# A change to a kernel

A Trainium2 kernel in raw Bass. Each change is traced through the code before it is run; then its result is given, and at the end why.

## The inputs

From the reference program:

~~~python
kernel_name = 'mk_xattn_ffn_d1_seqx_r4_0ca18f'
~~~

The reference program's inputs, by name, type and shape:

~~~text
x: float32 [16, 128, 1024]
ctx_4096: float32 [16, 128, 1024]
L0_xattn_Wq: float32 [512, 128]
L0_xattn_Wk: float32 [512, 128]
L0_xattn_Wv: float32 [512, 128]
L0_xattn_Wo: float32 [128, 512]
L0_xattn_bo: float32 [128]
L0_xattn_g: float32 [1, 128, 1]
L0_ffn_Wq: float32 [64, 1024]
L0_ffn_Wr: float32 [48, 64]
L0_ffn_aux_keys: float32 [256, 64]
L0_ffn_aux_values: float32 [256, 1024]
L0_ffn_Wvd: float32 [64, 1024]
L0_ffn_Wvu: float32 [1024, 64]
L0_ffn_Wu1: float32 [256, 1024]
L0_ffn_bu1: float32 [256]
L0_ffn_Wu2: float32 [1, 256]
L0_ffn_bu2: float32 [1]
L0_ffn_gate_w1: float32 []
L0_ffn_gate_bias: float32 []
L0_ffn_log_rel: float32 [256]
~~~

## The kernel

This version passes the check below. Parts that the changes do not touch are left out, as marked.

~~~python
import concourse.bass as bass
from concourse import mybir
from contextlib import ExitStack
F32 = mybir.dt.float32
F32R = mybir.dt.float32r
ALU = mybir.AluOpType
ACT = mybir.ActivationFunctionType
AX = mybir.AxisListType.X
P = 128
B = 16
C = 128
N = 1024
H, DH = 8, 64
HD = H * DH
T = HD // P
J = N // P
HALF = N // 2
PAIR = 2 * H
EARLY = 8
YB = 4
HX = 3
BY_VECTOR = 4
BLK = 32
QUAD = P // BLK
MOVED = 16 * QUAD * QUAD
BY_BLOCKS = (0, 1)
BY_PE = tuple(i for i in range(4) if i not in BY_BLOCKS)
OUT_ORDER = BY_PE + BY_BLOCKS
RESIDUAL_BY_VECTOR = B - 3
LN_EPS = 1e-5
NORM_FLOOR = 1e-24
BOT, RDIM, NSLOT, TOPK, VB = 64, 48, 256, 8, 64
UH = N // 4
UQ = UH + BOT
NEG = -3.0e38
TAU_LOW, TAU_HIGH, EARLY_EXIT = 0.5, 2.0, 0.05
def wait(engine, sem, value):
    if value > 0:
        engine.wait_ge(sem, value)
def place(h):
    return (h % 2) * (H // 2) + h // 2
def turned_by_pe(b, i):
    return len(BY_PE) * b + sum(t <= i for t in BY_PE)
def attention_ffn_kernel(nc, x, x_cols, ctx_rows, ctx_cols, WqT_raw, WkT_raw, Wv_rows, WoT_rows, bo_row, g_row, Wuq_cols,
# ... lines 45 to 47 left out
    with ctx:
        def sb(name, shape, dt=F32, scope=ctx):
            return scope.enter_context(nc.sbuf_tensor(name, shape, dt))
        def sem(name):
            return ctx.enter_context(nc.semaphore(name))
        X = sb("x_all", [P, B, N])
# ... lines 54 to 60 left out
        VV = sb("VV", [P, NSLOT // P, P])
# ... lines 62 to 105 left out
        U = sb("U", [P, H, C], scope=att)
        att.close()
        q_turned = nc.dram_tensor("q_turned", (2, P, QUAD, T * P), F32, kind="Internal").ap()
        o_turned = nc.dram_tensor("o_turned", (B, P, N), F32, kind="Internal").ap()
# ... lines 110 to 121 left out
        Wuq_in = sb("Wuq_in", [P, J, UQ], scope=ffn)
# ... lines 123 to 160 left out
        def ps(name, shape):
            return ctx.enter_context(nc.psum_tensor(name, shape, F32))
# ... lines 163 to 168 left out
        def k_psum(b, i):
            return q_slot if b == 0 and i % 2 else k_slot
        def unit_psum(b):
            return k_slot[:, b % 2 * HALF:(b % 2 + 1) * HALF]
        def early_step(b, i):
            return 4 * (b - B - 1) + i
# ... lines 175 to 177 left out
        def score_psum(b):
            return turn[:, b * HALF:(b + 1) * HALF] if b < 2 else small[b % 2]
        def query_psum(b):
            return q_slot[:, b % 2 * HALF:b % 2 * HALF + P]
        def last_parts(b):
            return [slice(0, HALF), slice(HALF, N)] if b == B - 1 else [slice(0, N)]
        logtotal_psum = gm[:, HALF - 1:HALF]
        colsum_psum = k_slot[:, HALF:HALF + UQ]
# ... lines 186 to 229 left out
        k_moved = [sem(f"k_moved{k}") for k in range(2)]
# ... lines 231 to 237 left out
        q_prod = sem("q_prod")
# ... lines 239 to 283 left out
        colsum_prod = sem("colsum_prod")
        wuq_centred = sem("wuq_centred")
# ... lines 286 to 320 left out
        PERIODS = B + 3
        TABLES, FFN_DMAS = 3, 4
        def has(b):
            return 0 <= b < B
        def moved(b):
            return MOVED * b - MOVED // 2 if b else 0
        @block.sync
        def _(sp):
            def load_ctx(b):
                wait(sp, ctx_hi_done, b)
                wait(sp, ctx_lo_done, b)
                sp.dma_start(ctx_in[:, :], ctx_rows[b]).then_inc(ctx_loaded, 16)
            def load_ctxT(b):
                wait(sp, g_prod, 2 * (b - 1))
                sp.dma_start(ctxT[:, b % 2, :, :], ctx_cols[b]).then_inc(ctxT_in[b % 2], 16)
            def load_x(b):
                sp.dma_start(X[:, b, :], x[b]).then_inc(x_in[b % 2], 16)
            def move_k(b, half):
                sp.wait_ge(k_T, 4 * b + 2 * half + 2)
                wait(sp, g_prod, 2 * (b - 1) + half + 1)
                for q in range(QUAD):
                    for a in range(QUAD // 2 if b == 0 or (b, half) == (B - 1, 1) else QUAD):
                        sp.dma_start(ekT[q * BLK:(q + 1) * BLK, 2 * half:2 * half + 2, a, :],
                                     kt[a * BLK:(a + 1) * BLK, 2 * half:2 * half + 2,
                                        q * J * BLK:(q + 1) * J * BLK]).then_inc(k_moved[half], 16)
            def q_out(b):
                sp.wait_ge(q_blocks, 2 * b + 2)
                wait(sp, q_back, 16 * QUAD * (b - 1))
                sp.dma_start(q_turned[b % 2].rearrange("p q x -> p (q x)"),
                             qt[:, :, :].rearrange("p i x -> p (i x)")).then_inc(q_written, 16)
            def load_hx(n):
                wait(sp, hT_lo_done, n - HX + 1)
                sp.dma_start(hx[:, n % HX, :], x_cols[n]).then_inc(hx_in[n % HX], 16)
            def load_ho(n):
                wait(sp, h_added, n - 1)
                sp.wait_ge(o_stored[n % 2], 16 * (n // 2 + 1))
                sp.dma_start(ho[:, n % 2, :], o_turned[n]).then_inc(ho_in[n % 2], 16)
            def ffn_tables():
                sp.wait_ge(wuq_lo, 1)
                sp.dma_start(bu1[:, :], bu1_row.broadcast_to([P, UH])).then_inc(bu1_in, 16)
                sp.wait_ge(q_prod, 4 * B)
                load_ho(1)
                load_hx(2)
                sp.wait_ge(q_prod, 4 * B)
                sp.wait_ge(g_prod, 2 * B)
                sp.wait_ge(m_prod, B)
                for src, dst in ((Wu2_row.broadcast_to([P, UH]), Wu2[:, :]),
                                 (bu2_row.broadcast_to([P, 1]), bu2[:, :]),
                                 (gate_w_row.broadcast_to([P, 1]), gate_w[:, :]),
                                 (gate_b_row.broadcast_to([P, 1]), gate_b[:, :])):
                    sp.dma_start(dst, src).then_inc(ffn_in, 16)
                sp.dma_start(WvuT_in[:, :], WvuT_raw).then_inc(wvu_in, 16)
            sp.dma_start(WkT_in, WkT_raw).then_inc(k_weights_in, 16)
            load_ctx(0)
            load_x(0)
            sp.dma_start(WqT_in, WqT_raw).then_inc(q_weights_in, 16)
            sp.dma_start(Wv_in, Wv_rows).then_inc(head_weights_in, 16)
            sp.dma_start(WoT_in, WoT_rows).then_inc(head_weights_in, 16)
            load_ctxT(0)
            load_ctx(1)
            load_x(1)
            sp.dma_start(ident[:, :], identity).then_inc(ident_in, 16)
            sp.dma_start(bo_bc[:, :], bo_row.broadcast_to([P, C])).then_inc(side_in, 16)
            sp.dma_start(g_bc[:, :], g_row.broadcast_to([P, C])).then_inc(side_in, 16)
            load_ctxT(1)
            for b in range(B + 1):
                if 2 <= b + 1 < B:
                    load_x(b + 1)
                if 2 <= b < B:
                    load_ctxT(b)
                if has(b):
                    move_k(b, 0)
                if b == B:
                    for half in range(2):
                        sp.wait_ge(k_moved[half], moved(B))
                    load_hx(0)
                    load_ho(0)
                    load_hx(1)
                if has(b - 1):
                    q_out(b - 1)
                if 2 <= b + 2 < B:
                    load_ctx(b + 2)
                if has(b):
                    move_k(b, 1)
                if b == B:
                    ffn_tables()
            for n in range(2, B):
                if n > 2:
                    load_hx(n)
                load_ho(n)
            for b in range(B - BY_VECTOR):
                sp.wait_ge(y_ready, b + 1)
                sp.dma_start(out[b], y_out[:, b % YB, :]).then_inc(out_stored[b % YB], 16)
            parts = 0
# ... lines 415 to 422 left out
        def _(pe):
            def product(dst, lhs, rhs):
                nc.tensor.matmul(dst, lhs[0], rhs[0], start=True, stop=False)
                nc.tensor.matmul(dst, lhs[1], rhs[0], start=False, stop=False)
                return nc.tensor.matmul(dst, lhs[0], rhs[1], start=False, stop=True)
            def k_tile(b, i):
                pe.wait_ge(ctx_lo_done, b + 1)
                wait(pe, k_exp, 4 * b + i - (4 * b + i <= 4))
                for n in range(2):
                    cols = slice(n * HALF, (n + 1) * HALF)
                    last = product(k_psum(b, i)[:, cols], [w[:, i * P:(i + 1) * P] for w in WkT],
                                   [ctx_hi[:, b % 2, cols], ctx_lo[:, b % 2, cols]])
                last.then_inc(k_prod, 1)
            def q_pair(b, i):
                pe.wait_ge(x_split, b + 1)
                wait(pe, q_sub, 4 * b + i)
                for n in range(2):
                    rows = slice((2 * i + n) * P, (2 * i + n + 1) * P)
                    last = product(q_slot[:, n * HALF:(n + 1) * HALF],
                                   [xn_hi[:, b % 2, rows], xn_lo[:, b % 2, rows]], [w[:, :] for w in WqT])
                last.then_inc(q_prod, 1)
            def q_turn(b, i):
                pe.wait_ge(q_mul, 4 * b + i + 1)
                for t in range(T):
                    for n in range(2):
                        last = nc.tensor.transpose(turn[:, (2 * t + n) * P:(2 * t + n + 1) * P],
                                                   qs_sb[:, i % 2, n * HALF + t * P:n * HALF + (t + 1) * P],
                                                   ident[:, :])
                last.then_inc(q_T, 1)
            def g_part(b, half, js):
                if js[0] == 0:
                    pe.wait_ge(k_moved[half], moved(b + 1))
                    if b == 0:
                        pe.wait_ge(k_moved_first[half], MOVED // 2)
# ... lines 457 to 465 left out
            def m_product(b):
                pe.wait_ge(g_copied, b + 1)
                for h in range(H):
                    r = DH * (h % 2)
                    last = nc.tensor.matmul(gm[r:r + DH, (h // 2) * C:(h // 2 + 1) * C],
                                            g_sb[:, h * DH:(h + 1) * DH], U[:, place(h), :], start=True, stop=True)
                last.then_inc(m_prod, 1)
# ... lines 473 to 493 left out
            def o_turn(b):
                pe.wait_ge(o_final, b + 1)
                for j in range(J):
                    if j // 2 in BY_BLOCKS:
                        cols = turn[:, 0:QUAD * P].rearrange("p (m a x) -> p a m x", m=QUAD, a=QUAD)[:, j, :, :]
                    else:
                        cols = turn[:, j * P:(j + 1) * P]
                    last = nc.tensor.transpose(cols, o_sb[:, b % 2, j, :], ident[:, :])
                last.then_inc(o_T, 1)
            def head_products():
                pe.wait_ge(head_weights_in, 16 * 2)
                for h in range(H):
                    r = DH * (h % 2)
                    last = nc.tensor.matmul(turn[:, place(h) * C:(place(h) + 1) * C], Wv_in[r:r + DH, h // 2, :],
                                            WoT_in[r:r + DH, h // 2, :], start=True, stop=True)
                last.then_inc(u_prod, 1)
            def value_products(s):
                pe.wait_ge(values_in, 16 * 2)
                for j in range(J):
                    last = nc.tensor.matmul(ob[:, s * VB:(s + 1) * VB], valuesT[:, j, s * P:(s + 1) * P],
                                            WvdT[:, j, :], start=(j == 0), stop=(j == J - 1))
                last.then_inc(vv_prod, 1)
            def router_product():
                pe.wait_ge(table_in, 16 * TABLES)
                nc.tensor.matmul(ob[0:RDIM, NSLOT:2 * NSLOT], WrT, keysT, start=True, stop=True).then_inc(rk_prod, 1)
            def score_product():
                pe.wait_ge(vv_copied, 1)
                pe.wait_ge(rk_copied, 1)
                nc.tensor.matmul(ob[0:BOT, 0:NSLOT], Wr_in, rkT, start=True, stop=True).then_inc(b1_prod, 1)
            def column_sums():
                pe.wait_ge(k_exp, 4 * B)
                pe.wait_ge(wuq_in, 16)
                for j in range(J):
                    last = nc.tensor.matmul(colsum_psum, ones[:, :], Wuq_in[:, j, :], start=(j == 0), stop=(j == J - 1))
                last.then_inc(colsum_prod, 1)
            def hidden_products(b, k):
                pe.wait_ge(hT_hi_done, b + 1)
# ... lines 531 to 539 left out
            def query_transpose(b, k):
                if b == 0:
                    pe.wait_ge(q_sub, 4 * B)
                    pe.wait_ge(query_ones, 1)
                pe.wait_ge(rows_copied, b + 1)
                wait(pe, query_done, b - 1)
                nc.tensor.transpose(query_psum(b), q_rows[:, k, :], ident[:, :]).then_inc(rows_T, 1)
            def score(b):
                pe.wait_ge(query_done, b + 1)
                if b >= 4:
                    pe.wait_ge(masked, b - 1)
                nc.tensor.matmul(score_psum(b), query[:, b, :], scoreB[:, :], start=True, stop=True).then_inc(scores, 1)
            def hidden_step(b):
                if b == 0:
                    pe.wait_ge(wuq_hi, 1)
                    pe.wait_ge(wuq_lo, 1)
                if b == EARLY + 5:
                    pe.wait_ge(logsum_done, 1)
                    pe.wait_ge(mt_copied, B)
                    nc.tensor.matmul(logtotal_psum, ones[:, :], logsum[:, :], start=True, stop=True).then_inc(logtotal, 1)
                if b < B:
                    hidden_products(b, b % 2)
                if b > 0:
                    query_transpose(b - 1, (b - 1) % 2)
                if b == B - 2:
                    pe.wait_ge(log_rel_in, 16 * 2)
                    pe.wait_ge(x1_done, B)
                    for n in range(2):
                        score(n)
                if b == B - 1:
                    pe.wait_ge(normv_step, 1)
                    pe.wait_ge(o_copied, 2 * B)
                    for n in range(2, 4):
                        score(n)
            used = []
            def take_turn(user, b, i=0):
                if used:
                    copied, n = used.pop()
                    pe.wait_ge(copied, n)
                if user is q_turn:
                    used.append((q_copied, turned_by_pe(b, i)))
                elif b < RESIDUAL_BY_VECTOR:
                    used.append((o_back, b + 1))
                else:
                    used.append((x1_done, b + 1))
            pe.wait_ge(k_weights, 2)
            for b in range(PERIODS):
                p, o, e = b - 1, b - 2, b - 3
                for i in range(4):
                    if has(b):
                        k_tile(b, i)
                    if b == 1 and i == 0:
                        value_products(0)
                    if b == 1 and i == 1:
                        value_products(1)
                        router_product()
                    qb, qi = (p, i - 2) if i >= 2 else (o, i + 2)
                    if has(qb) and qi in BY_PE:
                        if qb == 0 and qi == BY_PE[0]:
                            pe.wait_ge(u_done, 1)
                            pe.wait_ge(ident_in, 16)
                        take_turn(q_turn, qb, qi)
                        q_turn(qb, qi)
                    if has(p):
                        if p == 0 and i == 0:
                            pe.wait_ge(q_weights, 2)
                            pe.wait_ge(k_exp, 4)
# ... lines 607 to 611 left out
                        if i == 3:
                            m_product(p)
                    if b == B + 1 and i > 0:
                        hidden_step(early_step(b, i))
                    if has(o):
                        o_pair(o, i)
                    if has(p) and i == 2:
                        g_part(p, 1, range(0, 8))
                    if has(e) and i == 2:
                        take_turn(o_turn, e)
                        o_turn(e)
                    if b == 0 and i == 3:
                        head_products()
                    if b == 1 and i == 2:
                        score_product()
                    if b == B and i == 1:
                        column_sums()
                    if early_step(b, i) >= 0 and (b > B + 1 or i == 0):
                        hidden_step(early_step(b, i))
            for b in range(EARLY, B + 1):
                hidden_step(b)
            def w_transpose(b, k):
                pe.wait_ge(w_done, b + 1)
                wait(pe, wT_copied, b)
                for s in range(NSLOT // P):
                    last = nc.tensor.transpose(w_psum[:, s * C:(s + 1) * C], w_sb[:, k, s * P:(s + 1) * P],
                                               ident[:, :])
                last.then_inc(w_T, 1)
            def z_product(b, k):
                pe.wait_ge(wT_copied, b + 1)
                if b == 0:
                    pe.wait_ge(masked, 2)
                wait(pe, z_split, b)
                for s in range(NSLOT // P):
                    last = nc.tensor.matmul(z_psum, VV[:, s, :], wT[:, k, s, :], start=(s == 0),
                                            stop=(s == NSLOT // P - 1))
                last.then_inc(z_prod, 1)
# ... lines 649 to 674 left out
        def _(act):
            def ctx_high(b):
                act.wait_ge(ctx_loaded, 16 * (b + 1))
                wait(act, k_prod, 4 * (b - 1))
                nc.scalar.copy(ctx_hi[:, b % 2, :], ctx_in[:, :]).then_inc(ctx_hi_done, 1)
            def x_layernorm(b):
                act.wait_ge(x_rstd, b + 1)
                act.wait_ge(x_nb, b + 1)
                wait(act, x_split, b)
                nc.scalar.activation(xn[:, :], X[:, b, :], ACT.Identity, bias=nb[:, :],
                                     scale=rstd[:, :]).then_inc(x_norm, 1)
            def x_high(b):
                act.wait_ge(x_norm, b + 1)
                wait(act, q_prod, 4 * (b - 1))
                nc.scalar.copy(xn_hi[:, b % 2, :], xn[:, :]).then_inc(x_hi, 1)
            def k_exponential(b, i):
                act.wait_ge(k_max, 4 * b + i + 1)
                wait(act, k_T, 4 * b + i - 1)
                wait(act, krec_done, b - 1)
                nc.scalar.activation(ek[:, i % 2, :], k_psum(b, i)[:, :], ACT.Exp, bias=nkm[:, i:i + 1],
                                     accum_out=ksum[:, b % 2, i:i + 1]).then_inc(k_exp, 1)
            def g_copy(b):
                act.wait_ge(g_prod, 2 * (b + 1))
                wait(act, m_prod, b)
                nc.scalar.copy(g_sb[:, :], gm[:, :]).then_inc(g_copied, 1)
            def q_exponential(b, i):
                act.wait_ge(q_sub, 4 * b + i + 1)
                nc.scalar.activation(qs_sb[:, i % 2, :], qs_sb[:, i % 2, :], ACT.Exp).then_inc(q_exp, 1)
            def q_copy(b, i):
                act.wait_ge(q_T, turned_by_pe(b, i))
                wait(act, o_prod, 4 * (b - 1) + OUT_ORDER.index(i) + 1)
                nc.scalar.copy(q_hd[:, i, :], turn[:, :]).then_inc(q_copied, 1)
            def q_in(b):
# ... lines 708 to 713 left out
                for q in range(QUAD):
                    nc.scalar.dma_start(q_hd[q * BLK:(q + 1) * BLK, 0:2, :].rearrange("r i (a x) -> r (i a) x", a=2),
                                 q_turned[b % 2, :, q, :].rearrange("(a r) x -> r a x", a=QUAD)).then_inc(q_back, 16)
            def move_last():
                act.wait_ge(k_T, 4 * B)
                act.wait_ge(g_prod, 2 * (B - 1))
                for q in range(QUAD):
                    for a in range(QUAD // 2, QUAD):
                        nc.scalar.dma_start(ekT[q * BLK:(q + 1) * BLK, 2:4, a, :],
                                            kt[a * BLK:(a + 1) * BLK, 2:4, q * J * BLK:(q + 1) * J * BLK]).then_inc(k_moved[1], 16)
            def o_copy(b, half):
                act.wait_ge(o_prod, 4 * b + 2 * (half + 1))
# ... lines 726 to 733 left out
            def o_square(b, half):
                act.wait_ge(o_copied, 2 * b + half + 1)
                wait(act, rn_pow, b)
                wait(act, l2_sum, 2 * b + half)
                first = 2 * OUT_ORDER[2 * half]
                for j in range(first, first + 4):
                    last = nc.scalar.activation(junk[:, j % 4, :], o_sb[:, b % 2, j, :], ACT.Square,
                                                accum_out=l2[:, j:j + 1])
                last.then_inc(l2_sum, 1)
            def o_scale(b):
                act.wait_ge(o_T, b + 1)
                act.wait_ge(o_stored[b % 2], 16 * (b // 2 + 1))
                wait(act, nm2_done, b - 1)
                nc.scalar.activation(o_sb[:, b % 2, :, :].rearrange("p j c -> p (j c)"), turn[:, :], ACT.Copy,
                                     accum_out=osum[:, b % 2:b % 2 + 1]).then_inc(o_back, 1)
            def o_store(b):
                act.wait_ge(o_final, b + 1)
                nc.scalar.dma_start(o_turned[b], o_sb[:, b % 2, :, :].rearrange("p j c -> p (j c)")).then_inc(
                    o_stored[b % 2], 16)
            def square_sum(b):
                act.wait_ge(x1_done, b + 1)
                act.wait_ge(nm2_done, b + 1)
                wait(act, ve2_done, b)
                nc.scalar.activation(o_sb[:, b % 2, :, :].rearrange("p j c -> p (j c)"), X[:, b, :], ACT.Square,
                                     bias=nm2[:, b % 2:b % 2 + 1], accum_out=ssq[:, :]).then_inc(ssq_done, 1)
            def mt_scale(b):
                act.wait_ge(m_prod, b + 1)
                act.wait_ge(krec_done, b + 1)
                wait(act, o_prod, 4 * (b - 1))
                for t in range(T):
                    last = nc.scalar.mul(mt_sb[:, b % 2, t, :], gm[:, t * C:(t + 1) * C], krec[:, t:t + 1])
                last.then_inc(mt_copied, 1)
            def hidden_sum(b):
                act.wait_ge(nb2_done, b + 1)
                act.wait_ge(one_rstd2_done, b + 1)
                nc.scalar.activation(X[:, b, :], X[:, b, :], ACT.Identity, bias=nb2[:, b, :],
                                     scale=one_rstd2[:, b, :]).then_inc(y_done, 1)
            def hT_high(b, k):
                act.wait_ge(h_added, b + 1)
                wait(act, units_prod, b - 1)
                nc.scalar.copy(hT[0][:, k, :, :], hx[:, b % HX, :].rearrange("p (j c) -> p j c", j=J)).then_inc(hT_hi_done, 1)
            def unit_gelu(b, k):
                act.wait_ge(units_biased, b + 1)
                nc.scalar.activation(units[:, k, :], units[:, k, :], ACT.Gelu_apprx_tanh).then_inc(gelu_done, 1)
            def unit_sum(b, k):
                act.wait_ge(gelu_weighted, b + 1)
                nc.scalar.activation(units[:, k, :], units[:, k, :], ACT.Identity,
                                     accum_out=learned[:, b, :]).then_inc(learned_done, 1)
            def hidden_step(b):
                if b + 1 < B:
                    hT_high(b + 1, (b + 1) % 2)
                if has(b - 1):
                    unit_gelu(b - 1, (b - 1) % 2)
                if has(b):
                    hidden_sum(b)
                if b == EARLY + 3:
                    act.wait_ge(varh_step, 2)
                    nc.scalar.activation(logv[:, :], varh[:, :], ACT.Ln, bias=ones[:, 0:1]).then_inc(logv_done, 1)
                if 0 < b < B:
                    unit_sum(b - 1, (b - 1) % 2)
# ... lines 794 to 806 left out
            for b in range(PERIODS):
                p, o, e = b - 1, b - 2, b - 3
                for i in range(4):
                    if i == 0 and has(o):
                        mt_scale(o)
                    if b == B + 1 and i == 0:
                        act.wait_ge(q_prod, 4 * B)
                        hT_high(0, 0)
                    if i == 0 and has(e):
                        o_copy(e, 1)
                    if i == 2 and has(o):
                        o_copy(o, 0)
                    if i == 1 and has(o):
                        q_in(o)
                    qb, qi = (p, i - 1) if i else (o, 3)
                    if has(qb):
                        q_exponential(qb, qi)
                    qb, qi = (p, i - 2) if i >= 2 else (o, i + 2)
                    if has(qb) and qi in BY_PE:
                        q_copy(qb, qi)
                    if b == B and i == 0:
                        act.wait_ge(k_prod, 4 * B)
                        act.wait_ge(ctx_lo_done, B)
                        nc.scalar.dma_start(Wuq_in[:, :, :], Wuq_cols).then_inc(wuq_in, 16)
                    if b == B and i == 0:
                        move_last()
                    if 0 < b < B:
                        k_exponential(b, i)
                    if i == 1 and 0 < b and has(b + 1):
                        ctx_high(b + 1)
                    if i == 0 and has(e):
                        o_square(e, 1)
                    if i == 3 and has(o):
                        o_square(o, 0)
                    if i == 3 and 0 <= e < RESIDUAL_BY_VECTOR:
                        o_scale(e)
                    if i == 1 and 0 < b < B:
                        x_layernorm(b)
                    if i == 1 and 0 <= e - 1 < RESIDUAL_BY_VECTOR:
                        square_sum(e - 1)
                    if b == B and i == 3:
                        act.wait_ge(wuq_centred, 1)
                        nc.scalar.copy(WuqT[0][:, :, :], Wuq_in[:, :, :]).then_inc(wuq_hi, 1)
                    if i == 2:
                        if has(e):
                            o_store(e)
                        if has(p):
                            g_copy(p)
                        if 0 < b < B:
                            x_high(b)
                    if b == 1 and i == 0:
                        act.wait_ge(u_prod, 1)
                        nc.scalar.mul(U[:, :, :].rearrange("p h c -> p (h c)"), turn[:, :],
                                      float(DH) ** -0.5).then_inc(u_done, 1)
                    if b == 1 and i == 1:
                        act.wait_ge(vv_prod, NSLOT // P)
# ... lines 863 to 878 left out
            def softmax_exp(b, k):
                act.wait_ge(logits_ready, b + 1)
                wait(act, w_T, b - 1)
                nc.scalar.activation(w_sb[:, k, :], logits[:, k, :], ACT.Exp, bias=nlmax[:, k:k + 1],
                                     accum_out=wsum[:, b, :]).then_inc(w_done, 1)
            def wT_copy(b, k):
                act.wait_ge(w_T, b + 1)
                wait(act, z_prod, b - 1)
                nc.scalar.copy(wT[:, k, :, :].rearrange("p s c -> p (s c)"), w_psum).then_inc(wT_copied, 1)
            def zT_copy(b, k):
                act.wait_ge(z_prod, b + 1)
                wait(act, f_prod, b - 1)
                nc.scalar.copy(zT[:, k, :], z_psum).then_inc(z_copied, 1)
            def f_scale(b, k):
                act.wait_ge(oscale_done, b // 2 + 1)
                act.wait_ge(f_prod, b + 1)
                wait(act, out_stored[b % YB], 16 * (b // YB))
                nc.scalar.mul(y_out[:, b % YB, :], slot[k][:, :], oscale[:, b, :]).then_inc(f_scaled, 1)
# ... lines 897 to 916 left out
        def _(pool):
            def ctx_low(b):
                pool.wait_ge(ctx_hi_done, b + 1)
                nc.gpsimd.tensor_tensor(ctx_lo[:, b % 2, :], ctx_in[:, :], ctx_hi[:, b % 2, :].bitcast(F32),
                                        ALU.subtract).then_inc(ctx_lo_done, 1)
            def rstd_pow(b):
                pool.wait_ge(x_mv, b + 1)
                wait(pool, x_norm, b)
                nc.gpsimd.tensor_scalar(ve[:, :], mv1[:, b, 1:2], LN_EPS, None, ALU.add).then_inc(x_ve, 1)
                pool.wait_ge(x_ve, b + 1)
                nc.gpsimd.tensor_tensor(rstd[:, :], ve[:, :], half_neg[:, 0:1], ALU.pow).then_inc(x_rstd, 1)
                if b > 0:
                    pool.wait_ge(x_rstd, b + 1)
                    nc.gpsimd.tensor_tensor(mr[:, :], mv1[:, b, 0:1], rstd[:, :], ALU.mult).then_inc(x_mr, 1)
                    pool.wait_ge(x_mr, b)
                    nc.gpsimd.tensor_scalar(nb[:, :], mr[:, :], -1.0, None, ALU.mult).then_inc(x_nb, 1)
            def x_low(b):
                pool.wait_ge(x_hi, b + 1)
                nc.gpsimd.tensor_tensor(xn_lo[:, b % 2, :], xn[:, :], xn_hi[:, b % 2, :].bitcast(F32),
                                        ALU.subtract).then_inc(x_split, 1)
            def q_scale(b, i):
                pool.wait_ge(q_rec, 4 * b + i + 1)
                e = qs_sb[:, i % 2, :].rearrange("p (m d) -> p m d", d=DH)
                nc.gpsimd.tensor_tensor(e, e, qrec[:, i % 2, :].unsqueeze(2).broadcast_to([P, PAIR, DH]),
                                        ALU.mult).then_inc(q_mul, 1)
            def mt_bias(b):
                pool.wait_ge(mt_copied, b + 1)
                pool.wait_ge(bo_halved, 1)
                nc.gpsimd.tensor_tensor(mt_sb[:, b % 2, 0, :], mt_sb[:, b % 2, 0, :], bo_bc[:, :],
                                        ALU.add).then_inc(mt_biased, 1)
            def norm_scale(b):
                pool.wait_ge(l2_sum, 2 * (b + 1))
                nc.gpsimd.tensor_scalar(l2c[:, :], l2[:, :], NORM_FLOOR, None, ALU.max).then_inc(l2_clamped, 1)
                pool.wait_ge(l2_clamped, b + 1)
                nc.gpsimd.tensor_tensor(rn[:, :], l2c[:, :], half_neg[:, 0:J], ALU.pow).then_inc(rn_pow, 1)
                pool.wait_ge(rn_pow, b + 1)
                nc.gpsimd.tensor_tensor(o_sb[:, b % 2, :, :], o_sb[:, b % 2, :, :],
                                        rn[:, :].unsqueeze(2).broadcast_to([P, J, C]), ALU.mult).then_inc(o_scaled, 1)
                pool.wait_ge(o_scaled, b + 1)
                pool.wait_ge(g_scaled, 1)
                nc.gpsimd.tensor_tensor(o_sb[:, b % 2, :, :], o_sb[:, b % 2, :, :],
                                        g_bc[:, :].unsqueeze(1).broadcast_to([P, J, C]), ALU.mult).then_inc(o_final, 1)
            def residual(b):
                pool.wait_ge(o_back, b + 1)
                nc.gpsimd.tensor_tensor(X[:, b, :], X[:, b, :], o_sb[:, b % 2, :, :].rearrange("p j c -> p (j c)"),
                                        ALU.add).then_inc(x1_done, 1)
                nc.gpsimd.tensor_scalar(mv2[:, b, 0:1], osum[:, b % 2:b % 2 + 1], 1.0 / N, mv1[:, b, 0:1], ALU.mult,
                                        ALU.add).then_inc(mean2_done, 1)
                pool.wait_ge(mean2_done, b + 1)
                wait(pool, ssq_done, b - 1)
                nc.gpsimd.tensor_scalar(nm2[:, b % 2:b % 2 + 1], mv2[:, b, 0:1], -1.0, None,
                                        ALU.mult).then_inc(nm2_done, 1)
            def rstd2_pow(b):
                if b < RESIDUAL_BY_VECTOR:
                    pool.wait_ge(ssq_done, b + 1)
                    nc.gpsimd.tensor_scalar(mv2[:, b, 1:2], ssq[:, :], 1.0 / N, None, ALU.mult).then_inc(mv2_done, 1)
                pool.wait_ge(mv2_done, b + 1)
                nc.gpsimd.tensor_scalar(ve2[:, :], mv2[:, b, 1:2], LN_EPS, None, ALU.add).then_inc(ve2_done, 1)
                pool.wait_ge(ve2_done, b + 1)
                nc.gpsimd.tensor_tensor(rstd2[:, b, :], ve2[:, :], half_neg[:, 0:1], ALU.pow).then_inc(rstd2_done, 1)
                pool.wait_ge(rstd2_done, b + 1)
                nc.gpsimd.tensor_tensor(mr2[:, :], mv2[:, b, 0:1], rstd2[:, b, :], ALU.mult).then_inc(mr2_done, 1)
                pool.wait_ge(mr2_done, b + 1)
                nc.gpsimd.tensor_scalar(nb2[:, b, :], mr2[:, :], -1.0, None, ALU.mult).then_inc(nb2_done, 1)
                nc.gpsimd.tensor_scalar(one_rstd2[:, b, :], rstd2[:, b, :], 1.0, None, ALU.add).then_inc(one_rstd2_done, 1)
            def h_add(b):
                pool.wait_ge(hx_in[b % HX], 16 * (b // HX + 1))
                pool.wait_ge(ho_in[b % 2], 16 * (b // 2 + 1))
                nc.gpsimd.tensor_tensor(hx[:, b % HX, :], hx[:, b % HX, :], ho[:, b % 2, :], ALU.add).then_inc(h_added, 1)
            nc.gpsimd.memset(half_neg[:, :], -0.5).then_inc(consts, 1)
            nc.gpsimd.memset(ones[:, :], 1.0).then_inc(consts, 1)
# ... lines 988 to 990 left out
            def move_k(half):
                pool.wait_ge(k_T, 2 * half + 2)
                for q in range(QUAD):
                    for a in range(QUAD // 2, QUAD):
                        nc.gpsimd.dma_start(ekT[q * BLK:(q + 1) * BLK, 2 * half:2 * half + 2, a, :],
                                            kt[a * BLK:(a + 1) * BLK, 2 * half:2 * half + 2,
                                               q * J * BLK:(q + 1) * J * BLK]).then_inc(k_moved_first[half], 16)
# ... lines 998 to 1009 left out
            for b in range(PERIODS):
                p, o, e = b - 1, b - 2, b - 3
                for i in range(4):
# ... lines 1013 to 1016 left out
                    if i == 3 and 0 < b < B:
                        x_low(b)
                    qb, qi = (p, i - 1) if i else (o, 3)
                    if has(qb):
                        q_scale(qb, qi)
                    if i == 2 and b > 0 and has(b + 1):
                        ctx_low(b + 1)
                    if i == 0 and 0 < b < B:
                        rstd_pow(b)
                    if i == 2 and has(e - 1) and e - 1 >= RESIDUAL_BY_VECTOR:
                        rstd2_pow(e - 1)
                    if i == 3 and 0 <= e - 1 < RESIDUAL_BY_VECTOR:
                        rstd2_pow(e - 1)
                    if i == 1 and has(e):
                        norm_scale(e)
                    if b == B and i == 3:
                        for half in range(2):
                            pool.wait_ge(k_moved[half], moved(B))
                        h_add(0)
                    if b == B + 1 and i == 0:
                        h_add(1)
                    if early_step(b, i) == 0:
                        pool.wait_ge(q_prod, 4 * B)
                        nc.gpsimd.memset(q_rows[:, :, BOT:P], 1.0).then_inc(query_ones, 1)
                    if early_step(b, i) >= 0:
                        h_add(early_step(b, i) + 2)
            rstd2_pow(B - 1)
            def output_scale(b):
                pool.wait_ge(wrec_done, b // 2 + 1)
                pool.wait_ge(gate_done, 1)
                nc.gpsimd.tensor_tensor(oscale[:, b:b + 2, :], wrec[:, b:b + 2, :], gate[:, b:b + 2, :],
                                        ALU.mult).then_inc(oscale_done, 1)
            for b in range(EARLY, B):
                if b + 2 < B:
# ... lines 1051 to 1056 left out
            for b in range(B - BY_VECTOR):
# ... lines 1058 to 1061 left out
                nc.gpsimd.tensor_tensor(y_out[:, b % YB, :], y_out[:, b % YB, :], X[:, b, :],
                                        ALU.add).then_inc(y_ready, 1)
            output_scale(B - 2)
        @block.vector
        def _(dve):
            V = nc.vector
            def x_statistics(b):
                dve.wait_ge(x_in[b % 2], 16 * (b // 2 + 1))
                for s in range(2):
                    V.bn_stats(st1[:, 6 * s:6 * s + 6], X[:, b, s * HALF:(s + 1) * HALF]).then_inc(x_stats, 1)
                dve.wait_ge(x_stats, 2 * (b + 1))
                wait(dve, x_nb, b)
                wait(dve, x_rstd, b)
                V.bn_aggr(mv1[:, b, :], st1[:, :]).then_inc(x_mv, 1)
            def x_bias():
                dve.wait_ge(x_rstd, 1)
                V.scalar_tensor_tensor(nb[:, :], mv1[:, 0, 0:1], -1.0, rstd[:, :], ALU.mult,
                                       ALU.mult).then_inc(x_nb, 1)
            def k_maximum(b, i):
                dve.wait_ge(k_prod, 4 * b + i + 1)
                V.tensor_reduce(nkm[:, i:i + 1], k_psum(b, i)[:, :], AX, ALU.max, negate=True).then_inc(k_max, 1)
            def k_turn(b, i):
                dve.wait_ge(k_exp, 4 * b + i + 1)
                wait(dve, k_moved[i // 2], moved(b))
                if b == 1:
                    dve.wait_ge(k_moved_first[i // 2], MOVED // 2)
                V.transpose(kt[:, i, :], ek[:, i % 2, :]).then_inc(k_T, 1)
            def k_scale(b):
                dve.wait_ge(k_exp, 4 * (b + 1))
                wait(dve, mt_copied, b)
                V.reciprocal(krec[:, :], ksum[:, b % 2, :]).then_inc(krec_done, 1)
            def q_shift(b, i):
                n = 4 * b + i
                q = q_slot[:, :].rearrange("p (m d) -> p m d", d=DH)
                dve.wait_ge(q_prod, n + 1)
                wait(dve, q_sub, n)
                V.tensor_reduce(qm[:, :], q, AX, ALU.max).then_inc(q_max, 1)
# ... lines 1099 to 1103 left out
                V.tensor_tensor(qs_sb[:, i % 2, :].rearrange("p (m d) -> p m d", d=DH), q,
                                qm[:, :].unsqueeze(2).broadcast_to([P, PAIR, DH]), ALU.subtract).then_inc(q_sub, 1)
            def q_reciprocal(b, i):
                n = 4 * b + i
                dve.wait_ge(q_exp, n + 1)
                wait(dve, q_rec, n)
                V.tensor_reduce(qsum[:, :], qs_sb[:, i % 2, :].rearrange("p (m d) -> p m d", d=DH), AX,
                                ALU.add).then_inc(q_sum, 1)
                dve.wait_ge(q_sum, n + 1)
                wait(dve, q_mul, n - 1)
                V.reciprocal(qrec[:, i % 2, :], qsum[:, :]).then_inc(q_rec, 1)
# ... lines 1115 to 1123 left out
            def residual(b):
                dve.wait_ge(o_T, b + 1)
                dve.wait_ge(x1_done, b)
                V.tensor_tensor(X[:, b, :], turn[:, :], X[:, b, :], ALU.add).then_inc(x1_done, 1)
            def statistics(b):
                dve.wait_ge(x1_done, b + 1)
                wait(dve, mv2_done, b)
                for s in range(2):
                    V.bn_stats(st2[:, 6 * s:6 * s + 6], X[:, b, s * HALF:(s + 1) * HALF]).then_inc(stats2, 1)
                dve.wait_ge(stats2, 2 * (b - RESIDUAL_BY_VECTOR + 1))
                V.bn_aggr(mv2[:, b, :], st2[:, :]).then_inc(mv2_done, 1)
            def hT_low(b, k):
                dve.wait_ge(hT_hi_done, b + 1)
                wait(dve, units_prod, b - 1)
                V.tensor_tensor(hT[1][:, k, :, :], hx[:, b % HX, :].rearrange("p (j c) -> p j c", j=J),
                                hT[0][:, k, :, :].bitcast(F32), ALU.subtract).then_inc(hT_lo_done, 1)
            def unit_bias(b, k):
                dve.wait_ge(units_prod, b + 1)
                if b == 0:
                    dve.wait_ge(bu1_in, 16)
                dve.wait_ge(rstd2_done, b + 1)
                wait(dve, learned_done, b - 1)
                V.scalar_tensor_tensor(units[:, k, :], unit_psum(b)[:, 0:UH], rstd2[:, b, :], bu1[:, :],
                                       ALU.mult, ALU.add).then_inc(units_biased, 1)
            def query_rows(b, k):
                wait(dve, rows_T, b - 1)
                V.tensor_scalar_mul(q_rows[:, k, 0:BOT], unit_psum(b)[:, UH:UQ], rstd2[:, b, :]).then_inc(rows_copied, 1)
            def query_copy(b, k):
                dve.wait_ge(rows_T, b + 1)
                V.tensor_copy(query[:, b, :], query_psum(b)).then_inc(query_done, 1)
            def unit_weights(b, k):
                dve.wait_ge(gelu_done, b + 1)
                V.tensor_tensor(units[:, k, :], units[:, k, :], Wu2[:, :], ALU.mult).then_inc(gelu_weighted, 1)
# ... lines 1157 to 1165 left out
            def gate_argument():
                dve.wait_ge(normv_step, 4)
                dve.wait_ge(gate_tanh, 1)
                V.scalar_tensor_tensor(gb[:, :], ga[:, :], 1.25, normv[:, :], ALU.mult, ALU.add).then_inc(gate_step, 1)
                dve.wait_ge(gate_step, 1)
                V.tensor_scalar(ga[:, :], gb[:, :], 0.0, 5.0, ALU.max, ALU.min).then_inc(gate_step, 1)
                dve.wait_ge(gate_step, 2)
                V.tensor_scalar(gb[:, :], ga[:, :], -TAU_LOW, 1.0 / (TAU_HIGH - TAU_LOW), ALU.add,
                                ALU.mult).then_inc(gate_step, 1)
                dve.wait_ge(gate_step, 3)
                V.tensor_scalar(ga[:, :], gb[:, :], 0.0, 1.0, ALU.max, ALU.min).then_inc(gate_arg, 1)
            def gate_value():
                dve.wait_ge(gate_tanh, 2)
                V.tensor_scalar(ga[:, :], gb[:, :], 0.5, 0.5, ALU.mult, ALU.add).then_inc(gate_step, 1)
                dve.wait_ge(gate_step, 4)
                V.scalar_tensor_tensor(gate[:, :, 0], ga[:, :], EARLY_EXIT, ga[:, :], ALU.is_ge,
                                       ALU.mult).then_inc(gate_done, 1)
            def top_max(b):
                dve.wait_ge(scores, b + 1)
                V.max(top8[:, b % 2, :], score_psum(b)[:, 0:NSLOT]).then_inc(top_step, 1)
            def top_replace(b):
                dve.wait_ge(top_step, 2 * b + 1)
                wait(dve, outside_done, b)
                V.match_replace(replaced[:, :], top8[:, b % 2, :], score_psum(b)[:, 0:NSLOT], NEG).then_inc(top_step, 1)
            def top_mask(b):
                dve.wait_ge(top_step, 2 * b + 2)
                wait(dve, masked, b)
                V.tensor_tensor(outside[:, :], replaced[:, :], score_psum(b)[:, 0:NSLOT],
                                ALU.is_equal).then_inc(outside_done, 1)
            def top_logits(b):
                dve.wait_ge(outside_done, b + 1)
                wait(dve, w_done, b - 1)
                V.scalar_tensor_tensor(logits[:, b % 2, :], outside[:, :], NEG, score_psum(b)[:, NSLOT:2 * NSLOT],
                                       ALU.mult, ALU.add).then_inc(masked, 1)
            def logit_max(b):
                dve.wait_ge(masked, b + 1)
                V.tensor_reduce(nlmax[:, b % 2:b % 2 + 1], logits[:, b % 2, :], AX, ALU.max,
                                negate=True).then_inc(logits_ready, 1)
            def weight_reciprocal(b):
                dve.wait_ge(w_done, b + 2)
                V.reciprocal(wrec[:, b:b + 2, :], wsum[:, b:b + 2, :]).then_inc(wrec_done, 1)
            def z_low(b, k):
                dve.wait_ge(z_copied, b + 1)
                V.tensor_tensor(zT[VB:P, k, :], z_psum[VB:P, :], zT[VB:P, k, :].bitcast(F32),
                                ALU.subtract).then_inc(z_split, 1)
            def finish(b, k):
                dve.wait_ge(oscale_done, b // 2 + 1)
                dve.wait_ge(f_prod, b + 1)
                dve.wait_ge(y_done, b + 1)
                wait(dve, out_stored[b % YB], 16 * (b // YB))
                for cols in last_parts(b):
                    V.scalar_tensor_tensor(y_out[:, b % YB, cols], slot[k][:, cols], oscale[:, b, :], X[:, b, cols],
                                           ALU.mult, ALU.add).then_inc(y_last, 1)
            def hidden_step(b):
                if b == 1:
                    dve.wait_ge(ffn_in, 16 * FFN_DMAS)
                if b == 0:
                    for half in range(2):
                        dve.wait_ge(k_moved[half], moved(B))
                if b + 1 < B:
                    hT_low(b + 1, (b + 1) % 2)
                if b == B - 1:
                    top_max(0)
                    top_replace(0)
                    top_mask(0)
                    top_max(1)
                    top_logits(0)
                if b == B:
                    top_replace(1)
                    top_mask(1)
                    top_logits(1)
                if has(b - 1):
                    unit_weights(b - 1, (b - 1) % 2)
                if b == B - 1:
                    logit_max(0)
                if b == B:
                    logit_max(1)
                    top_max(2)
                if b < B:
                    unit_bias(b, b % 2)
                    query_rows(b, b % 2)
                if has(b - 1):
                    query_copy(b - 1, (b - 1) % 2)
            def weights_low(weights, raw, done):
                dve.wait_ge(done, 1)
                V.tensor_tensor(weights[1][:, :], raw, weights[0][:, :].bitcast(F32), ALU.subtract).then_inc(done, 1)
            weights_low(WkT, WkT_in, k_weights)
            dve.wait_ge(ctx_hi_done, 1)
            V.tensor_tensor(ctx_lo[:, 0, :], ctx_in[:, :], ctx_hi[:, 0, :].bitcast(F32),
                            ALU.subtract).then_inc(ctx_lo_done, 1)
            x_statistics(0)
            weights_low(WqT, WqT_in, q_weights)
            x_bias()
            k_maximum(0, 0)
            for i in range(1, 4):
                k_maximum(0, i)
                k_turn(0, i - 1)
            for b in range(PERIODS):
                p, o, e = b - 1, b - 2, b - 3
                for i in range(4):
                    kb, ki = (b, i - 1) if i else (p, 3)
                    if has(kb) and b > 0:
                        k_turn(kb, ki)
                    if b == B + 1 and i == 0:
                        hT_low(0, 0)
                    if 0 < b < B:
                        k_maximum(b, i)
                    qb, qi = (p, i - 1) if i else (o, 3)
                    if has(qb):
                        q_reciprocal(qb, qi)
                    if i == 0 and 0 < b < B:
                        x_statistics(b)
                    if i == 1:
                        if has(p):
                            k_scale(p)
                    qb, qi = (p, i - 2) if i >= 2 else (o, i + 2)
                    if has(qb) and qi in BY_BLOCKS:
                        q_block_turn(qb, qi)
                    if has(p):
                        q_shift(p, i)
                    if i == 3 and has(e) and e >= RESIDUAL_BY_VECTOR:
                        residual(e)
                    if i == 1 and has(e - 1) and e - 1 >= RESIDUAL_BY_VECTOR:
                        statistics(e - 1)
                    if b == 0 and i == 3:
                        dve.wait_ge(side_in, 16 * 2)
                        V.tensor_scalar_mul(bo_bc[:, :], bo_bc[:, :], 0.5).then_inc(bo_halved, 1)
                        V.tensor_scalar_mul(g_bc[:, :], g_bc[:, :], float(C) ** 0.5).then_inc(g_scaled, 1)
                    if b == B and i == 2:
                        dve.wait_ge(colsum_prod, 1)
                        V.scalar_tensor_tensor(Wuq_in[:, :, :], colsum_psum.unsqueeze(1).broadcast_to([P, J, UQ]), -1.0 / N,
                                               Wuq_in[:, :, :], ALU.mult, ALU.add).then_inc(wuq_centred, 1)
                    if b == B and i == 3:
                        dve.wait_ge(k_T, 4 * B)
                        dve.wait_ge(wuq_hi, 1)
                        V.tensor_tensor(WuqT[1][:, :, :], Wuq_in[:, :, :], WuqT[0][:, :, :].bitcast(F32),
                                        ALU.subtract).then_inc(wuq_lo, 1)
                    if early_step(b, i) >= 0:
                        hidden_step(early_step(b, i))
            statistics(B - 1)
            for n, src in enumerate((bu2, gate_w, gate_b)):
                last = V.tensor_scalar_mul(half3[:, n:n + 1], src[:, :], 0.5)
            last.then_inc(half3_done, 1)
            dve.wait_ge(rstd2_done, B)
            V.tensor_tensor(varh[:, :], mv2[:, :, 1], rstd2[:, :, 0], ALU.mult).then_inc(varh_step, 1)
            dve.wait_ge(varh_step, 1)
            V.tensor_tensor(varh[:, :], varh[:, :], rstd2[:, :, 0], ALU.mult).then_inc(varh_step, 1)
            for b in range(EARLY, B + 1):
                if b == EARLY + 1:
# ... lines 1315 to 1344 left out
INPUTS = ["x", "ctx_4096", "L0_xattn_Wq", "L0_xattn_Wk", "L0_xattn_Wv", "L0_xattn_Wo", "L0_xattn_bo", "L0_xattn_g",
# ... lines 1346 to 1350 left out
    def tiles(m):
        return m.reshape(-1, P, m.shape[1]).transpose(1, 0, 2)
    def row(name):
        return a[name].reshape(1, -1)
# ... lines 1355 to 1384 left out
def kernel(**inputs):
# ... lines 1386 to 1390 left out
    aps = {n: nc.dram_tensor(n, a.shape, mybir.dt.from_np(a.dtype), kind="ExternalInput").ap()
           for n, a in arrays.items()}
    out = nc.dram_tensor("out", (B, C, N), F32, kind="ExternalOutput").ap()
# ... lines 1394 to 1397 left out
~~~

## The check

Each version is built for the chip and then run in the instruction-level simulator with its race detector on. The run must end, and the outputs must be finite and agree with the reference within bounds. A version can fail by a data race, a semaphore race, a deadlock, NaN or inf, wrong values, a read of memory that it has not written, or a refusal by the build. The simulator fills memory that was never written with NaN and refuses most reads of bytes that still belong to an earlier tile.

## Change 1, to the kernel above

~~~diff
--- before.py
+++ after.py
@@ -359,9 +359,6 @@
                 sp.wait_ge(wuq_lo, 1)
                 sp.dma_start(bu1[:, :], bu1_row.broadcast_to([P, UH])).then_inc(bu1_in, 16)
                 sp.wait_ge(q_prod, 4 * B)
-                load_ho(1)
-                load_hx(2)
-                sp.wait_ge(q_prod, 4 * B)
                 sp.wait_ge(g_prod, 2 * B)
                 sp.wait_ge(m_prod, B)
                 for src, dst in ((Wu2_row.broadcast_to([P, UH]), Wu2[:, :]),
@@ -396,6 +393,9 @@
                     load_hx(0)
                     load_ho(0)
                     load_hx(1)
+                    sp.wait_ge(q_prod, 4 * B)
+                    load_ho(1)
+                    load_hx(2)
                 if has(b - 1):
                     q_out(b - 1)
                 if 2 <= b + 2 < B:
@@ -588,6 +588,8 @@
                 for i in range(4):
                     if has(b):
                         k_tile(b, i)
+                    if b == B and i == 1:
+                        column_sums()
                     if b == 1 and i == 0:
                         value_products(0)
                     if b == 1 and i == 1:
@@ -624,8 +626,6 @@
                         head_products()
                     if b == 1 and i == 2:
                         score_product()
-                    if b == B and i == 1:
-                        column_sums()
                     if early_step(b, i) >= 0 and (b > B + 1 or i == 0):
                         hidden_step(early_step(b, i))
             for b in range(EARLY, B + 1):
@@ -825,13 +825,13 @@
                     if has(qb) and qi in BY_PE:
                         q_copy(qb, qi)
                     if b == B and i == 0:
+                        move_last()
+                    if 0 < b < B:
+                        k_exponential(b, i)
+                    if b == B - 1 and i == 3:
                         act.wait_ge(k_prod, 4 * B)
                         act.wait_ge(ctx_lo_done, B)
                         nc.scalar.dma_start(Wuq_in[:, :, :], Wuq_cols).then_inc(wuq_in, 16)
-                    if b == B and i == 0:
-                        move_last()
-                    if 0 < b < B:
-                        k_exponential(b, i)
                     if i == 1 and 0 < b and has(b + 1):
                         ctx_high(b + 1)
                     if i == 0 and has(e):
@@ -844,7 +844,7 @@
                         x_layernorm(b)
                     if i == 1 and 0 <= e - 1 < RESIDUAL_BY_VECTOR:
                         square_sum(e - 1)
-                    if b == B and i == 3:
+                    if b == B and i == 1:
                         act.wait_ge(wuq_centred, 1)
                         nc.scalar.copy(WuqT[0][:, :, :], Wuq_in[:, :, :]).then_inc(wuq_hi, 1)
                     if i == 2:
@@ -1029,9 +1029,8 @@
                         rstd2_pow(e - 1)
                     if i == 1 and has(e):
                         norm_scale(e)
-                    if b == B and i == 3:
-                        for half in range(2):
-                            pool.wait_ge(k_moved[half], moved(B))
+                        h_add(0)
+                    if b == B and i == 2:
                         h_add(0)
                     if b == B + 1 and i == 0:
                         h_add(1)
@@ -1266,6 +1265,10 @@
                     kb, ki = (b, i - 1) if i else (p, 3)
                     if has(kb) and b > 0:
                         k_turn(kb, ki)
+                    if b == B and i == 1:
+                        dve.wait_ge(colsum_prod, 1)
+                        V.scalar_tensor_tensor(Wuq_in[:, :, :], colsum_psum.unsqueeze(1).broadcast_to([P, J, UQ]), -1.0 / N,
+                                               Wuq_in[:, :, :], ALU.mult, ALU.add).then_inc(wuq_centred, 1)
                     if b == B + 1 and i == 0:
                         hT_low(0, 0)
                     if 0 < b < B:
@@ -1291,11 +1294,7 @@
                         dve.wait_ge(side_in, 16 * 2)
                         V.tensor_scalar_mul(bo_bc[:, :], bo_bc[:, :], 0.5).then_inc(bo_halved, 1)
                         V.tensor_scalar_mul(g_bc[:, :], g_bc[:, :], float(C) ** 0.5).then_inc(g_scaled, 1)
-                    if b == B and i == 2:
-                        dve.wait_ge(colsum_prod, 1)
-                        V.scalar_tensor_tensor(Wuq_in[:, :, :], colsum_psum.unsqueeze(1).broadcast_to([P, J, UQ]), -1.0 / N,
-                                               Wuq_in[:, :, :], ALU.mult, ALU.add).then_inc(wuq_centred, 1)
-                    if b == B and i == 3:
+                    if b == B and i == 1:
                         dve.wait_ge(k_T, 4 * B)
                         dve.wait_ge(wuq_hi, 1)
                         V.tensor_tensor(WuqT[1][:, :, :], Wuq_in[:, :, :], WuqT[0][:, :, :].bitcast(F32),
~~~

### Trace

1. The hunks, in order.
 - Sync, `ffn_tables`: `load_ho(1)`, `load_hx(2)` and one of two `q_prod` waits leave.
 - Sync, main loop at b == 16: `wait_ge(q_prod, 64)`, `load_ho(1)`, `load_hx(2)` are added after `load_hx(1)`; buffers `ho`, `hx`, semaphores `ho_in[1]`, `hx_in[2]`.
 - PE: `column_sums()` at b == 16, i == 1 moves from the end of the slot to just after `k_tile`; PSUM `k_slot[:, 512:512+UQ]`, semaphore `colsum_prod`.
 - ACT: the `Wuq_in` DMA moves from b == 16, i == 0 to b == 15, i == 3, after `k_exponential`; `move_last` stays at b == 16, i == 0.
 - ACT: the copy into `WuqT[0]` moves from b == 16, i == 3 to i == 1; `wuq_centred`, `wuq_hi`.
 - Pool: the block with two `k_moved` waits goes. One `h_add(0)` appears under `norm_scale(e)`, at its indentation, and another under `if b == B and i == 2`.
 - DVE: centring moves from i == 2 to the start of i == 1, and the low part `WuqT[1]` from i == 3 to the end of i == 1, both at b == 16.

2. Sync hunks. `load_ho(1)` calls `wait(sp, h_added, 0)`, which `wait` skips, then needs `o_stored[1] >= 16`, given by `o_store(1)` at ACT's b = 4. `load_hx(2)` calls `wait(sp, hT_lo_done, 0)`, also skipped. Could the new `q_prod` wait stand ahead of something that `q_prod` needs? `q_prod` = 64 comes from `q_pair(15, 3)`, which needs `x_split` 16 and `q_sub` 63. `q_out(15)` follows the wait, but what depends on it is the output side of batch 15, in later periods. `q_out(14)` was issued in sync's b = 15 trip. The printed lines show no cycle here. Which older bytes `ho` and `hx` share depends on scopes that are left out.

3. PE `column_sums`. It waits for `k_exp >= 64` and `wuq_in >= 16`. The last use of `k_slot` as scores is `k_psum(15, 3)`, read by `k_maximum(15, 3)` and then by `k_exponential(15, 3)`, the 64th `k_exp` increment. The exponential itself waits on `k_max` 64, so both reads are finished before the bank is overwritten. This closes.

4. ACT DMA at b = 15, i = 3. It waits `k_prod >= 64`, met because `k_exponential(15, 3)` just before already needed `k_max` 64. It also waits `ctx_lo_done >= 16`, whose last increment is `ctx_low(15)` in pool's b = 14. The waits that guarded the DMA travelled with it. The buffers underneath `Wuq_in` are set in left-out lines, so that overlap is not decided here.

5. The centring chain at b = 16, i = 1. PE produces `colsum_prod` 1; DVE centres and gives `wuq_centred` 1; ACT copies and gives `wuq_hi` 1; DVE subtracts and gives `wuq_lo` 1. Could DVE's wait on `wuq_hi` precede work that ACT's slot needs? DVE's `q_reciprocal(15, 0)` and `q_shift(15, 1)` are both issued before the `wuq_hi` wait, and ACT's `q_exponential(15, 0)` needs `q_sub` 61, from `q_shift(15, 0)` in the previous slot. The DVE operand `colsum_psum` is its only PSUM input, so the one-PSUM-input limit that the Trainium skill gives in "PSUM — Partial Sum Buffer" holds. No fault appears in this chain by the printed waits.

6. Pool hunk, read as Python. The result is:
 `if i == 1 and has(e):` / `norm_scale(e)` / `h_add(0)`, then `if b == B and i == 2:` / `h_add(0)`.
 The first call is not limited to b == 16. With e = b - 3, it runs at i == 1 of b = 3 (e = 0), at b = 10 (e = 7), and so on to b = 18 (e = 15), sixteen times.

7. Question: when can the first one, at b = 3, i = 1, go on? `h_add(0)` begins `pool.wait_ge(hx_in[0], 16)` and `pool.wait_ge(ho_in[0], 16)`. The printed increments of `hx_in` are those of `load_hx`, and of `ho_in` those of `load_ho`. Index 0 of each gets its first increment from `load_hx(0)` and `load_ho(0)`, which sync issues under `if b == B`, after `sp.wait_ge(k_moved[half], moved(B))`. So pool at period 3 waits for sync to reach period 16.

8. Question: can sync reach period 16 without pool? Pool's remaining work includes `ctx_low(4)`, placed at b = 3, i = 2, after the blocked call. Counting `ctx_lo_done`: DVE's printed subtract supplies batch 0; pool's `ctx_low(2)` at b = 1 and `ctx_low(3)` at b = 2 supply two more; batch 1's producer falls in left-out lines. With it the count is 4, the value PE needs to run `k_tile(3, i)`.
 Sync's trip b = 3 calls `load_ctx(5)`, whose lines are `wait(sp, ctx_hi_done, 5)` and `wait(sp, ctx_lo_done, 5)`. The fifth `ctx_lo_done` is `ctx_low(4)`. Sync therefore stops no later than there, thirteen trips short of `load_hx(0)`.

9. A second path checks this independently of `load_ctx`. PE's `k_tile(4, 0)` waits `ctx_lo_done >= 5`, which never comes. `k_prod` then stops at 16, so `k_exp` and `k_T` stop at 16 or below. Sync's `move_k(4, 0)` needs `k_T >= 18`. That also stops sync before period 16.
 A third path: `q_scale(2, 1)` at pool's b = 3, i = 2 never runs, so `q_mul` stays at 9 (eight from batches 0 and 1, one from `q_scale(2, 0)`). The turn of pair (2, 1) cannot start.

10. Could an engine reorder past the wait? Pool's waits sit in its own instruction stream, and each engine has one such stream with its own program counter, as the Trainium skill states in "Trainium Architecture — The Big Picture". `ctx_low(4)` stands later in that stream, so it cannot be issued until the wait is met. The cycle is pool at `hx_in[0]`, then sync at `ctx_lo_done` 5, then pool again. It does not depend on timing.

11. Is pool certain to arrive at that call? Its preceding work at b = 3, i = 1 is `q_scale(2, 0)` and `norm_scale(0)`, served by batches that the other engines still process normally; even an earlier stop would not let the run end. Every other hunk acts at b = 15 or later, so none can produce a fault before the block.

12. Had pool somehow passed, `h_add(0)` would add `ho[:, 0, :]` into `hx[:, 0, :]` again and push `h_added` beyond the batch count, corrupting later waits. That is secondary, since execution does not get there.

13. Weighing. The moved centring chain and loads show no fault by printed lines, with the aliasing of left-out buffers undecided but reached only after period 14. The extra `h_add(0)` under `norm_scale(e)` holds pool at period 3 for a load issued in period 16, while that period needs `ctx_low(4)` from pool. This is certain on every schedule and met first: the forecast is a deadlock.

Verdict before the run: it deadlocks (chance of passing: 2 in 100).

### Result

The version deadlocked.

~~~text
DeadlockException: Deadlock detected!
simulate(): machine quiescent with 6 timeline(s) still parked — deadlock:
  Core 0: PL waits for SP, SP waits for DVE, DVE waits for PL.
  Core 0: PL is stuck at I-6152 (EventSemaphore, just before kernel.py:985): hx_in0 (Sem203) is 0 and must be >= 16. SP I-746 (DMACopy, kernel.py:353) would add 16, but comes 489 instructions after I-196, where SP is stuck; 5 more instructions would add to it.
  Core 0: SP is stuck at I-196 (EventSemaphore, just before kernel.py:349): q_blocks (Sem168) is 5 and must be >= 6. DVE I-7267 (StreamTranspose, kernel.py:1120) would add 1, but comes 1 instruction after I-7266, where DVE is stuck; 26 more instructions would add to it.
  Core 0: DVE is stuck at I-7266 (EventSemaphore, just before kernel.py:1120): q_mul (Sem165) is 9 and must be >= 10. PL I-6155 (TensorTensor, kernel.py:940) would add 1, but comes 2 instructions after I-6152, where PL is stuck; 54 more instructions would add to it.
  Core 0: PE is stuck at I-1349 (EventSemaphore, just before kernel.py:425): ctx_lo_done (Sem144) is 4 and must be >= 5. PL I-6157 (TensorTensor, kernel.py:920) would add 1, but comes 3 instructions after I-6152, where PL is stuck; 11 more instructions would add to it.
  Core 0: ACT is stuck at I-4497 (Activation, kernel.py:702): q_sub (Sem161) is 11 and must be >= 12. DVE I-7273 (TensorTensor, kernel.py:1103) would add 1, but comes 5 instructions after I-7266, where DVE is stuck; 52 more instructions would add to it.
~~~

## Trying a fix

Steps 6 to 8 found this fault: PL I-6152 waits for hx_in0 at 0 of 16, in the unguarded `h_add(0)` under `norm_scale(e)`; PE's ctx_lo_done at 4 of 5 and DVE's q_mul at 9 of 10 follow. The guarded call at `i == 2` must stay.

~~~diff
--- before.py
+++ after.py
@@ -1030,5 +1030,4 @@
                     if i == 1 and has(e):
                         norm_scale(e)
-                        h_add(0)
                     if b == B and i == 2:
                         h_add(0)
~~~

Pool no longer asks for `hx_in[0]` in period 3, and `h_add(0)` runs once, at `b == B` and `i == 2`, after loads that sync issues behind its `k_moved` waits. The moved centring chain and loads close by the printed waits. The risk is memory shared through left-out scopes, above all under `Wuq_in`, `WuqT`, `ho` and `hx`, where an earlier access may have lost an order that the old position gave. A pass is likelier than not. Chance of passing: 77 in 100.

The patched version passed the check.

The run confirms that removing the extra call ends the deadlock, though the patched version was not run on a chip. The patch cures the fault, adds no order and gives up no intended part of the change. The moved loads, centring chain and removed Pool waits passed together, so none was tested alone. The cause's "unguarded" is false: `if i == 1 and has(e):` guards the call, but does not limit it to b = 16.

## Why change 1 failed

A wait must not stand, in its engine's stream, ahead of work on which its own increment depends; the code's cross-engine waits give this rule. Before the change, `if b == B and i == 3:` held `h_add(0)` back until the trip in which Sync issues its loads. A chip would hang too: the Trainium skill, in "Debugging Trainium Hangs", names unsatisfiable waits as a cause.

The trace in hindsight. Steps 6 to 8 decided it, by reading the indentation, comparing the call's first trip with the load's, and finding that Sync's earlier trips need Pool work placed after the call.

Step 10 is false in "then sync at `ctx_lo_done` 5": Sync stops earlier in trip 3, in `q_out(2)`, at `q_blocks` 5 of 6. Step 9's third path, `q_mul` at 9, is the link the message reports. It leaned on the left-out body of `q_block_turn`.

Step 8 relied on a left-out producer for batch 1; the message confirms `ctx_lo_done` 4.

The patched version settles, for this check, the moved centring chain and early loads, and Pool's removed `k_moved` waits, which no step examined. Step 12's repeated addition was not run; the patched version lacks the extra calls.

To carry over. When a call containing a semaphore wait is moved in an unrolled multi-engine loop, read its new indentation, find the first trip on which it runs, and compare that with the trip that issues the matching increment. Then check whether that increment needs work placed after the wait on the same engine.
